# A change to a kernel

A Trainium2 kernel in raw Bass. Each change is traced through the code before it is run; then its result is given, and at the end why.

## The inputs

From the reference program:

~~~python
kernel_name = 'mk_conv_preact_d1_conv_nchw256_r2_0708f7'
_drawn_inputs = setup_inputs
def setup_inputs(seed: int=0):
    np.random.seed(seed)
    _w = jnp.asarray
    def _rec_inputs():
        import jax
        import jax.numpy as jnp
        _gk = jax.random.key(seed)
        x = 7.22e-05 + 1 * jax.random.normal(jax.random.fold_in(_gk, 1), (32, 128, 32, 32), jnp.float32)
        return x
    x = _rec_inputs()
    def _L0_conv_setup():
        import jax, jax.numpy as jnp
        import numpy as np
        EPS = 1e-05
        def _bn(x, gamma, beta, axes, ch_shape):
            mean = jnp.mean(x, axis=axes, keepdims=True)
            var = jnp.var(x, axis=axes, keepdims=True)
            xn = (x - mean) * jax.lax.rsqrt(var + EPS)
            return xn * gamma.reshape(ch_shape) + beta.reshape(ch_shape)
        key = jax.random.key(seed)
        ks = jax.random.split(key, 5)
        b, d, n1, n2 = (32, 128, 32, 32)
        k_dim, h, v = (16, 4, 32)
        n = n1 * n2
        m = n
        std_kv = 1.0 / np.sqrt(d)
        std_q = 1.0 / np.sqrt(d * k_dim)
        return {'x': jax.random.normal(ks[0], (b, d, n1, n2), jnp.float32), 'Wq': jax.random.normal(ks[1], (k_dim * h, d), jnp.float32) * std_q, 'Wk': jax.random.normal(ks[2], (k_dim, d), jnp.float32) * std_kv, 'Wv': jax.random.normal(ks[3], (v, d), jnp.float32) * std_kv, 'E': jax.random.normal(ks[4], (n, m, k_dim), jnp.float32), 'gamma_v': jnp.ones((m,), jnp.float32), 'beta_v': jnp.zeros((m,), jnp.float32), 'gamma_q': jnp.ones((k_dim,), jnp.float32), 'beta_q': jnp.zeros((k_dim,), jnp.float32)}
    _L0_conv_all = _L0_conv_setup()
    _L0_conv_in = {k: v for k, v in _L0_conv_all.items() if k in ('Wq', 'Wk', 'Wv', 'E', 'gamma_v', 'beta_v', 'gamma_q', 'beta_q')}
    del _L0_conv_all
    return {'x': x, 'L0_conv_Wq': _L0_conv_in['Wq'], 'L0_conv_Wk': _L0_conv_in['Wk'], 'L0_conv_Wv': _L0_conv_in['Wv'], 'L0_conv_E': _L0_conv_in['E'], 'L0_conv_gamma_v': _L0_conv_in['gamma_v'], 'L0_conv_beta_v': _L0_conv_in['beta_v'], 'L0_conv_gamma_q': _L0_conv_in['gamma_q'], 'L0_conv_beta_q': _L0_conv_in['beta_q']}
def setup_inputs(seed=0):
    import zlib
    import numpy as np
    out = dict(_drawn_inputs(seed))
    spreads = {'L0_conv_gamma_v': (1.0, 0.2),
     'L0_conv_beta_v': (0.0, 0.1),
     'L0_conv_gamma_q': (1.0, 0.2),
     'L0_conv_beta_q': (0.0, 0.1)}
    factors = {'L0_conv_Wk': 8.0}
    for name, (base, spread) in spreads.items():
        noise = np.random.default_rng([zlib.crc32(name.encode()), seed]).standard_normal(out[name].shape)
        drawn = base * np.exp(spread * noise) if base else spread * noise
        out[name] = jnp.asarray(drawn.astype(out[name].dtype))
    for name, factor in factors.items():
        out[name] = (out[name] * factor).astype(out[name].dtype)
    return out
~~~

## The kernel

This version passes the check below. Parts that the changes do not touch are left out, as marked.

~~~python
import concourse.bass as bass
from concourse import mybir
from contextlib import ExitStack
def lambda_conv_kernel(nc: bass.Bass, x, Wq, Wk, Wv, E, gamma_v, beta_v, gamma_q, beta_q, out):
    f32 = mybir.dt.float32
    f32r = mybir.dt.float32r
    ALU = mybir.AluOpType
    ACT = mybir.ActivationFunctionType
    AX = mybir.AxisListType
    P = 128
    B, C, H, W = x.shape
    D = C
    J = H * W // D
    N = H * W
    KD = Wk.shape[0]
    NH = Wq.shape[0] // KD
    V = Wv.shape[0]
    A = P // V
    G = B // A
    BV = B * V
    BH = B * NH
    QC, KC = KD * NH, KD
    PC = QC + KC + V
    TN = P // KD
    TILES = N // TN
    PAIRS = TILES // 2
    HALF = P // 2
    BANK = 512
    MJ = J // 2
    BC = BV // 2
    NP = 7
    PLAIN = 3
    PPB = 4
    BLOCKS = PAIRS // PPB
    GROUPS = PAIRS // 2
    GN = 4 * TN
    QT = 4
    GB = 4
    SLOTS = 3 * GB
    MAIN = 2 * GB
    BATCHES = [(0, 1), (1, 1), (2, 2), (4, 2), (6, 2)] + [(b, GB) for b in range(2 * GB, B, GB)]
    ACT_NORMED, ACT_BATCHES = 4, 3
    QS = 3
    V_PARTS = (range(0, 2), range(2, J))
    GN_C = C // 32
    EPS = 1e-5
    ctx = ExitStack()
    def sb(name, shape, dt=f32, stack=ctx):
        return stack.enter_context(nc.sbuf_tensor(name, shape, dt))
    with ctx:
# ... lines 51 to 137 left out
        pos = sb("pos", [P, 2, 2, BV])
        ps_a = ctx.enter_context(nc.psum_tensor("ps_a", [P, 2, BV], f32))
        ps_b = ctx.enter_context(nc.psum_tensor("ps_b", [P, 2, BV], f32))
        q_dram = nc.dram_tensor("q_dram", (C, A, J * KD, G * NH), f32).ap()
        bank_a, bank_b, bank_c = ps_a[:, 0, 0:BANK], ps_a[:, 0, BANK:BV], ps_a[:, 1, 0:BANK]
        bank_d = ps_a[:, 1, BANK:BV]
# ... lines 144 to 147 left out
        V_HI_SLOT = [0, 2, 3, 1, 4, 6, 5]
        B12_HI_SLOT, B12_LO_SLOT = 1, 6
        FIRST_SLOTS = ((0, 1, 2, 3), (4, 5, 6, 0), (1, 2, 3, 4))
        def raw_block(t, half, col):
            return t[:, half * MJ:(half + 1) * MJ, col * BC:(col + 1) * BC]
        def value_raw(i):
            return (raw_block(v_nat, 0, 0), t_raw[:, 1], t_raw[:, 0], raw_block(v_nat, 0, 1),
                    raw_block(v_nat, 1, 0), t_raw[:, 2], raw_block(v_nat, 1, 1))[i]
        def value_lo(i):
            return (raw_block(b_lo, 0, 0), t_lo[:, 1], t_lo[:, 0], raw_block(b_lo, 0, 1),
                    raw_block(b_lo, 1, 0), t_lo[:, 2], raw_block(b_lo, 1, 1))[i]
        def value_hi(i):
            return v_hi[:, V_HI_SLOT[i]]
        def e_block(tile, half):
            return e_nat[:, tile * TN:(tile + 1) * TN, half * MJ * KD:(half + 1) * MJ * KD
                         ].rearrange("p n (j k) -> p j n k", j=MJ)
        def e_source(i):
            return (e_block(0, 0), s_buf[:, 1], s_buf[:, 0], e_block(1, 0),
                    e_block(0, 1), e_block(1, 1), e_block(0, 1))[i]
        def first_block(n):
            return e_block(n % 2, n // 2)
        BANK_OF = ((bank_a, bank_a, bank_b, bank_a, bank_c, bank_a, bank_b),
                   (bank_d, bank_a, bank_b, bank_a, bank_c, bank_a, bank_b))
        STARTS = ((True, False, True, False, True, False, False), (True, True, True, False, True, False, False))
        BANKS = ((bank_a, 0, 0), (bank_b, 0, 1), (bank_c, 1, 0), (bank_d, 1, 1))
        ACDB, DACB = (0, 2, 3, 1), (3, 0, 2, 1)
        FINISH = (ACDB, ACDB, DACB)
        STOPS = (False, False, False, False, True, True, True)
        def x_in(s):
            return x_main[:, s] if s < MAIN else x_more[:, s - MAIN]
        def slots(k):
            b, count = BATCHES[k]
            return slice(b % SLOTS, b % SLOTS + count)
        def sem(name):
            return ctx.enter_context(nc.semaphore(name))
# ... lines 183 to 242 left out
        product_done = sem("product_done")
        evacuated = sem("evacuated")
        q_blk_loaded = [sem(f"q_blk_loaded{i}") for i in range(2)]
        q_diag_ready = sem("q_diag_ready")
        queried = sem("queried")
        res_loaded = sem("res_loaded")
        res_added = sem("res_added")
        res_stored = sem("res_stored")
# ... lines 251 to 257 left out
        def _(sp):
            def load_x(b, i):
                sp.dma_start(x_in(i), x_v[:, bass.ds(b, 1), :]).then_inc(x_loaded[i], 16)
            def held(value):
                return value if isinstance(value, int) else sp.snap(value)
            def load_e(p, tile):
                n = held(p * (2 * TN) + tile * TN)
                sp.dma_start(e_nat[:, tile * TN:(tile + 1) * TN], e_v[:, bass.ds(n, TN), :]).then_inc(e_loaded[tile], 16)
            def next_e(p):
                sp.wait_ge(e_lo_ready, p * NP + NP - 1)
                load_e(p + 1, 1)
                sp.wait_ge(e_lo_ready, p * NP + NP)
                load_e(p + 1, 0)
            def load_q(m, buf):
                sp.dma_start(q_blk[:, buf * QT:(buf + 1) * QT, :].rearrange("p c (a f) -> p (c a) f", a=A),
                             q_dram_v[:, bass.ds(held(m * (QT * A)), QT * A), :]).then_inc(q_blk_loaded[buf], 16)
            def load_res(grp, half):
                at = held(grp * GN)
                for a in range(A):
                    sp.dma_start(res[a * V:(a + 1) * V, :, half, :],
                                 x_q[:, a * G * NH:(a + 1) * G * NH, bass.ds(at, GN)]).then_inc(res_loaded, 16)
            def store_res(grp, half, begin=0, end=GN, rows=range(G * NH)):
                at = held(grp * GN + begin)
                for a in range(A):
                    sp.dma_start(out_q[:, a * G * NH + rows.start:a * G * NH + rows.stop, bass.ds(at, end - begin)],
                                 res[a * V:(a + 1) * V, rows.start:rows.stop, half, begin:end]).then_inc(res_stored, 16)
            def store_q(a):
                sp.wait_ge(proj_read, 8 * a + 8)
                sp.dma_start(q_dram[:, a], q_nat[:, a % QS].rearrange("p j k g h -> p (j k) (g h)")
                             ).then_inc(q_stored[a % QS], 16)
# ... lines 288 to 318 left out
            next_e(2)
            sp.wait_ge(q_diag_ready, 2)
            load_q(2, 0)
            sp.wait_ge(res_added, 2)
            store_res(0, 0)
            def even_loads(p, grp, half):
                next_e(p)
                sp.wait_ge(res_added, p)
                store_res(grp - 1, 1 - half)
            def odd_loads(p, grp, half, queries=True):
                next_e(p)
                sp.wait_ge(res_stored, grp * (16 * A))
                load_res(grp + 1, 1 - half)
                if queries:
                    sp.wait_ge(q_diag_ready, p + 1)
                    load_q(grp + 2, half)
            odd_loads(3, 1, 1)
            sp.wait_ge(queried, PPB)
            with sp.Fori(1, BLOCKS - 1) as blk:
                for half in range(2):
                    even_loads(blk * PPB + 2 * half, blk * 2 + half, half)
                    odd_loads(blk * PPB + 2 * half + 1, blk * 2 + half, half)
            even_loads(PAIRS - 4, GROUPS - 2, 0)
            odd_loads(PAIRS - 3, GROUPS - 2, 0, queries=False)
            even_loads(PAIRS - 2, GROUPS - 1, 1)
            sp.wait_ge(res_added, PAIRS - 1)
            store_res(GROUPS - 1, 1, 0, 2 * TN)
            sp.wait_ge(res_added, PAIRS)
            store_res(GROUPS - 1, 1, 2 * TN, GN, range(0, G * NH // 2))
            sp.wait_ge(res_added, PAIRS + 1)
            store_res(GROUPS - 1, 1, 2 * TN, GN, range(G * NH // 2, G * NH))
            sp.wait_ge(res_stored, (GROUPS + 2) * 16 * A)
        @block.gpsimd
        def _(pool):
            steps = [0]
            def link(ins):
                steps[0] += 1
                ins.then_inc(pool_step, 1)
                pool.wait_ge(pool_step, steps[0])
            pool.memset(ident[:], 0.0).then_inc(memsets, 1)
            pool.memset(group_avg[:], 1.0 / (4 * GN_C)).then_inc(memsets, 1)
            pool.memset(row_mask[:], 1.0).then_inc(memsets, 1)
            pool.memset(ones[:], 1.0).then_inc(consts, 1)
            pool.memset(inv_p[:], 1.0 / (P * 2 * A)).then_inc(consts, 1)
            pool.memset(minus_half[:], -0.5).then_inc(consts, 1)
            pool.wait_ge(memsets, 3)
            pool.affine_select(out=ident[:], in_=ident[:], compare_op=ALU.not_equal, fill=1.0, base=0,
# ... lines 366 to 378 left out
            def norm_images(k):
# ... lines 380 to 390 left out
                for i in range(sl.start, sl.stop):
                    xi = x_in(i)
                    pool.tensor_scalar(xi, xi, gn_rstd[:, i:i + 1], gn_bias[:, i:i + 1],
                                       ALU.mult, ALU.add).then_inc(x_normed, 1)
            def shift_keys(a):
                pool.wait_ge(key_spread_ready, a + 1)
                pool.tensor_tensor(keys[:, :, :, a], keys[:, :, :, a], key_spread[:].unsqueeze(1).to_broadcast([P, J, G, KD]),
                                   ALU.subtract).then_inc(keys_shifted, 1)
            def sum_keys(a):
                pool.wait_ge(keys_exp, a + 1)
                if a > 0:
                    pool.wait_ge(exp_summed, a)
                link(pool.tensor_tensor(level[:], keys[:, 0:4, :, a], keys[:, 4:8, :, a], ALU.add))
                link(pool.tensor_tensor(level[:, 0:2], level[:, 0:2], level[:, 2:4], ALU.add))
                of_a = exp_sum[:].rearrange("p (g a k) -> p g a k", a=A, k=KD)[:, :, a]
                pool.tensor_tensor(of_a, level[:, 0], level[:, 1], ALU.add).then_inc(exp_summed, 1)
            def values_rstd(part):
                js = slice(V_PARTS[part].start, V_PARTS[part].stop)
                pool.wait_ge(v_var_ready, part + 1)
                pool.tensor_tensor(v_rstd[:, js], v_var[:, js], minus_half[:, js], ALU.pow).then_inc(v_rstd_ready, 1)
            def first_lo(n):
                pool.wait_ge(e_hi_ready, n + 1 if n < 3 else NP)
                pool.tensor_tensor(e_lo[:, FIRST_SLOTS[0][n]], first_block(n), e_hi[:, FIRST_SLOTS[0][n]].bitcast(f32),
                                   ALU.subtract).then_inc(e_lo_ready, 1 if n < 3 else 4)
            def queries_rstd():
                pool.wait_ge(q_var_ready, 1)
                pool.tensor_tensor(q_tmp[:, 1:2], q_tmp[:, 0:1], minus_half[:, 0:1], ALU.pow).then_inc(q_rstd_ready, 1)
            def e_sums(p, first=False):
                pool.wait_ge(e_loaded[1], p * 16 + 16)
                if not first:
                    pool.wait_ge(e_lo_ready, p * NP - NP + 3)
                pool.tensor_tensor(s_buf[:, 0], e_block(1, 0), e_block(1, 1), ALU.add).then_inc(s_ready, 1)
                pool.wait_ge(s_ready, p * 4 - 4 * PLAIN + 1)
                pool.wait_ge(e_loaded[0], p * 16 + 16)
                pool.tensor_tensor(s_buf[:, 1], s_buf[:, 0], e_block(0, 0), ALU.subtract).then_inc(s_ready, 1)
                a21 = e_block(1, 0)
                pool.tensor_tensor(a21, e_block(0, 0), a21, ALU.subtract).then_inc(s_ready, 1)
            def e_last_sum(p):
                pool.wait_ge(e_lo_ready, p * NP + 5)
                pool.wait_ge(s_ready, p * 4 - 4 * PLAIN + 2)
                a12 = e_block(0, 1)
                pool.tensor_tensor(a12, a12, s_buf[:, 1], ALU.subtract).then_inc(s_ready, 1)
# ... lines 433 to 453 left out
            def pair(p):
                e_sums(p + 1)
                e_last_sum(p + 1)
# ... lines 457 to 465 left out
        def _(act):
            act.wait_ge(w_transposed, 1)
            nc.scalar.activation(w_cols[:], ps_a[:, 0, 0:PC], ACT.Copy).then_inc(w_ready, 1)
            def read_xt(b, i, first):
                act.wait_ge(x_transposed, b + 1)
                if not (first and i < 2):
                    act.wait_ge(projected, b - 1)
                nc.scalar.activation(x_t[:, i % 2], ps_a[:, i % 2], ACT.Copy).then_inc(xt_ready, 1)
            def read_proj(b, a, i, slot):
                act.wait_ge(projected, b + 1)
                pr = ps_b[:, i % 2].rearrange("p (j f) -> p j f", f=P)
                nc.scalar.activation(v_nat[:, :, i * P + a * V:i * P + (a + 1) * V],
                                     pr[:, :, QC + KC:PC], ACT.Copy).then_inc(values_read, 1)
                nc.scalar.activation(keys[:, :, i, a],
                                     pr[:, :, QC:QC + KC], ACT.Copy)
                nc.scalar.activation(q_nat[:, slot, :, :, i, :],
                                     pr[:, :, 0:QC].rearrange("p j (k h) -> p j k h", h=NH),
                                     ACT.Copy).then_inc(proj_read, 1)
            def exp_keys(a):
                act.wait_ge(keys_shifted, a + 1)
                nc.scalar.activation(keys[:, :, :, a], keys[:, :, :, a], ACT.Exp).then_inc(keys_exp, 1)
            def first_hi(p, n):
                if n < 2:
                    act.wait_ge(e_loaded[n], p * 16 + 16)
                if (p, n) in ((1, 3), (2, 0)):
                    act.wait_ge(half_done, 1)
                if (p, n) in ((2, 1), (2, 2)):
                    act.wait_ge(first_summed, 4)
                if (p, n) == (2, 3):
                    act.wait_ge(half_done, 2)
                ins = nc.scalar.activation(e_hi[:, FIRST_SLOTS[p][n]], first_block(n), ACT.Copy)
                ins.then_inc(e_hi_ready, 1 if n < 3 else 4)
# ... lines 498 to 512 left out
            def first_values_hi(c):
                nc.scalar.activation(v_hi[:, c, 0], v_nat[:, 0, c * BC:(c + 1) * BC], ACT.Identity, bias=v_shift[:, 0:1],
                                     scale=v_scale[:, 0:1]).then_inc(v_hi_first if c == 0 else v_hi_ready, 1)
            def values_hi(j):
                s = (0, 4)[j // MJ]
                nc.scalar.activation(v_hi[:, s:s + 2, j % MJ], v_nat[:, j].rearrange("p (c v) -> p c v", c=2), ACT.Identity,
                                     bias=v_shift[:, j:j + 1], scale=v_scale[:, j:j + 1]).then_inc(v_hi_ready, 1)
            def normalise(j):
                act.wait_ge(v_hi_ready, j + 1)
                nc.scalar.activation(v_nat[:, j], v_nat[:, j], ACT.Identity, bias=v_shift[:, j:j + 1],
                                     scale=v_scale[:, j:j + 1]).then_inc(v_normed_act, 1)
            def t_hi(i, n):
                act.wait_ge(t_ready, n)
                nc.scalar.activation(value_hi(i), value_raw(i), ACT.Copy).then_inc(t_hi_ready, 1)
            def norm_image(b, k):
                act.wait_ge(gn_biased, k + 1)
                xi = x_in(b)
                nc.scalar.activation(xi, xi, ACT.Identity, bias=gn_bias[:, b:b + 1], scale=gn_rstd[:, b:b + 1]
                                     ).then_inc(x_normed_act, 1)
# ... lines 532 to 576 left out
            def norm_queries(p, i, part):
                if part.start == 0:
                    if i % 2 == 0:
                        act.wait_ge(q_blk_loaded[i // 2], (p // PPB) * 16 + 16)
                    if i % 2 == 0 and not (isinstance(p, int) and p == 0):
                        act.wait_ge(queried, p)
                of = q_blk[:, (i % 4) * 2:(i % 4) * 2 + 2].rearrange("p t f -> p (t f)")
                to = q_diag[:, i % 2].rearrange("p t (f n) -> p n (t f)", n=TN)
                for n in part:
                    ins = nc.scalar.activation(to[:, n], of, ACT.Identity, bias=q_shift_n[:, n:n + 1], scale=q_scale_n[:, n:n + 1])
                if part.stop == TN:
                    ins.then_inc(q_diag_ready, 1)
            ALL = range(0, TN)
            PARTS = (range(0, 2), range(2, 4), range(4, 5), range(5, 6), range(6, 7), range(7, 8))
            def pair(p, i, last):
                split_hi(p, 6)
                if last:
                    norm_queries(p, i, ALL)
                else:
                    for n in range(NP - 1):
                        norm_queries(p, i, PARTS[n])
                        split_hi(p + 1, n)
# ... lines 599 to 623 left out
        def _(dve):
            steps = [0]
            def link(ins):
                steps[0] += 1
                ins.then_inc(dve_step, 1)
                dve.wait_ge(dve_step, steps[0])
# ... lines 630 to 649 left out
            def gn_finish(k):
                dve.wait_ge(gn_summed, k + 1)
                nc.vector.tensor_reduce(gn_out[:, slots(k)], gn_ps[:, 0:12 * BATCHES[k][1]].rearrange("p (b n s) -> p b s n", n=4, s=3),
                                        AX.X, ALU.add).then_inc(gn_read, 1)
            def value_stats(a, at, images=range(G), js=range(J)):
                dve.wait_ge(values_read, 8 * a + images.stop)
                for j in js:
                    of_a = v_nat[:, j].rearrange("p (g a v) -> p g a v", a=A, v=V)[:, images.start:images.stop, a]
                    ins = nc.vector.bn_stats(v_stats[:, j, at], of_a)
                return ins
            def some_query_stats(a, ks):
                dve.wait_ge(proj_read, 8 * a + 8)
                for k in ks:
                    ins = nc.vector.bn_stats(q_stats[:, k, a], q_nat[:, a % QS, :, k].rearrange("p j g h -> p j (g h)"))
                return ins
            def split_lo(p, i):
                dve.wait_ge(e_hi_ready, p * NP + i + 1)
                nc.vector.tensor_tensor(e_lo[:, i], e_source(i), e_hi[:, i].bitcast(f32),
                                        ALU.subtract).then_inc(e_lo_ready, 1)
            def first_lo(p, n):
                if (p, n) == (1, 0):
                    dve.wait_ge(e_lo_ready, NP)
                dve.wait_ge(e_hi_ready, p * NP + (n + 1 if n < 3 else NP))
                nc.vector.tensor_tensor(e_lo[:, FIRST_SLOTS[p][n]], first_block(n), e_hi[:, FIRST_SLOTS[p][n]].bitcast(f32),
                                        ALU.subtract).then_inc(e_lo_ready, 1 if n < 3 else 4)
            def value_split_lo(i):
                nc.vector.tensor_tensor(value_lo(i), value_raw(i), value_hi(i).bitcast(f32),
                                        ALU.subtract).then_inc(v_lo_ready, 1)
            def t_split_lo(i, n):
                dve.wait_ge(t_hi_ready, n)
                nc.vector.tensor_tensor(value_lo(i), value_raw(i), value_hi(i).bitcast(f32),
                                        ALU.subtract).then_inc(t_lo_ready, 1)
            def keys_max(a):
                dve.wait_ge(proj_read, 8 * a + 8)
                if a > 0:
                    dve.wait_ge(key_max_turned, a)
                link(nc.vector.tensor_tensor(top_level[:], keys[:, 0:4, :, a], keys[:, 4:8, :, a], ALU.max))
                link(nc.vector.tensor_tensor(top_level[:, 0:2], top_level[:, 0:2], top_level[:, 2:4], ALU.max))
                nc.vector.tensor_tensor(key_max[:], top_level[:, 0], top_level[:, 1], ALU.max).then_inc(key_max_ready, 1)
            def keys_top(a):
                dve.wait_ge(key_max_turned, a + 1)
                link(nc.vector.tensor_reduce(key_top[:], turned_ps, AX.X, ALU.max))
                if a > 0:
                    dve.wait_ge(key_top_spread, a)
                nc.vector.tensor_scalar(key_diag[:], ident[:], key_top[:], None, ALU.mult).then_inc(key_diag_ready, 1)
            def copy_key_top(a):
                dve.wait_ge(key_top_spread, a + 1)
                if a > 0:
                    dve.wait_ge(keys_shifted, a)
                nc.vector.tensor_copy(key_spread[:].rearrange("p g k -> p (g k)"), spread_ps).then_inc(key_spread_ready, 1)
            def group(a):
                value_stats(a, a)
                keys_max(a)
# ... lines 703 to 754 left out
            def evacuate_head(p, odd):
                dve.wait_ge(product_done, p * NP - PLAIN * NP + 1)
                ins = nc.vector.tensor_tensor(head[:], BANK_OF[odd][0], content[:, 0:BC], ALU.add)
                if odd:
                    for t in range(2):
                        ins = nc.vector.tensor_tensor(pos[:, odd, t, BC:BV], bank_d, content[:, BC:BV], ALU.add)
                ins.then_inc(evacuated, 1)
            def evacuate_a(p, n, to, plus):
                dve.wait_ge(product_done, p * NP - PLAIN * NP + n)
                nc.vector.tensor_tensor(to, bank_a, plus, ALU.add).then_inc(evacuated, 1)
            left, right = slice(0, BC), slice(BC, BV)
            def evacuate_u2(p, odd):
                if odd:
                    dve.wait_ge(evacuated, p * NP + 1)
                evacuate_a(p, 2, pos[:, odd, 0, right], pos[:, odd, 0, right] if odd else content[:, right])
            def evacuate_u3(p, odd):
                if odd:
                    dve.wait_ge(evacuated, p * NP + 1)
                evacuate_a(p, 4, pos[:, odd, 1, right], pos[:, odd, 1, right] if odd else content[:, right])
            def evacuate_c22(p, odd):
                dve.wait_ge(evacuated, p * NP + 3)
                nc.vector.tensor_tensor(pos[:, odd, 1, right], bank_b, pos[:, odd, 1, right], ALU.add).then_inc(evacuated, 1)
            def evacuate_c11(p, odd):
                dve.wait_ge(product_done, p * NP - PLAIN * NP + 5)
                dve.wait_ge(evacuated, p * NP + 1)
                nc.vector.tensor_tensor(pos[:, odd, 0, left], bank_c, head[:], ALU.add).then_inc(evacuated, 1)
            def evacuate_c21(p, odd):
                if odd:
                    dve.wait_ge(evacuated, p * NP + 1)
                evacuate_a(p, 6, pos[:, odd, 1, left], head[:] if odd else content[:, left])
            def evacuate_c12(p, odd):
                dve.wait_ge(product_done, p * NP - PLAIN * NP + 7)
                dve.wait_ge(evacuated, p * NP + 2)
                nc.vector.tensor_tensor(pos[:, odd, 0, right], bank_b, pos[:, odd, 0, right], ALU.add).then_inc(evacuated, 1)
            def evacuate_first(p):
                for n, (bank, t, col) in enumerate(BANKS[n] for n in FINISH[p]):
                    cols = (left, right)[col]
                    dve.wait_ge(first_summed, p * 4 + n + 1)
                    if n == 0 and p > 1:
                        dve.wait_ge(queried, p - 1)
                    nc.vector.tensor_tensor(pos[:, p % 2, t, cols], bank, content[:, cols], ALU.add
                                            ).then_inc(evacuated, 4 if n == 0 else 1)
            def add_out(p):
                if p % 2 == 0:
                    dve.wait_ge(res_loaded, max(p // 2 + 1, 2) * (16 * A))
                dve.wait_ge(queried, p + 1)
                r = res[:, :, (p // 2) % 2, (p % 2) * 2 * TN:(p % 2 + 1) * 2 * TN].rearrange("v f (t n) -> v f t n", t=2)
                s = ps_b[:, 0, 0:BANK].rearrange("v (t f n) -> v f t n", t=2, n=TN)
                nc.vector.tensor_tensor(r, s, r, ALU.add).then_inc(res_added, 1)
            def add_group(p, half):
                dve.wait_ge(res_loaded, p * (8 * A) + 16 * A)
                dve.wait_ge(queried, p + 2)
                r = res[:, :, half].rearrange("v f (t n) -> v f t n", t=4)
                s = ps_b[:, 0].rearrange("v (t f n) -> v f t n", t=4, n=TN)
                nc.vector.tensor_tensor(r, s, r, ALU.add).then_inc(res_added, 2)
            def add_half(p, half):
                dve.wait_ge(queried, p + 1 + half)
                rows = slice(half * G * NH // 2, (half + 1) * G * NH // 2)
                r = res[:, :, (p // 2) % 2, (p % 2) * 2 * TN:(p % 2 + 1) * 2 * TN].rearrange("v f (t n) -> v f t n", t=2)
                s = ps_b[:, 0, half * BANK:(half + 1) * BANK].rearrange("v (t f n) -> v f t n", t=2, n=TN)
                nc.vector.tensor_tensor(r[:, rows], s[:, rows], r[:, rows], ALU.add).then_inc(res_added, 1)
            def lam_scale():
                dve.wait_ge(lam_summed, 1)
                for a in range(A):
                    rows = slice(a * V, a * V + KD)
                    ins = nc.vector.reciprocal(inv_sum[rows], sum_ps[rows])
                link(ins)
                dve.wait_ge(lam_zeroed, 1)
                for a in range(A):
                    rows = slice(a * V, a * V + KD)
                    nc.vector.tensor_tensor(lam_diag[rows].rearrange("p (g a v) -> p a g v", a=A, v=V)[:, a],
                                            lam_ps[rows].rearrange("p (g v) -> p g v", v=V),
                                            inv_sum[rows].unsqueeze(2).to_broadcast([KD, G, V]), ALU.mult
                                            ).then_inc(lam_masked, G // A)
            def query_moments():
                dve.wait_ge(q_stats_done, A)
                sets = q_stats[:].rearrange("p k a (e s) -> p k (a e) s", s=3)
                link(nc.vector.tensor_tensor(sets[:, :, :, 0], sets[:, :, :, 1], sets[:, :, :, 1], ALU.mult))
                link(nc.vector.tensor_reduce(q_sum[:], sets.rearrange("p k n s -> p k s n"), AX.X, ALU.add))
                link(nc.vector.scalar_tensor_tensor(q_sq[:], q_sum[:, :, 2], 1.0 / (G * J * NH // 2), q_sum[:, :, 0], ALU.mult, ALU.add))
                nc.vector.tensor_copy(q_in[:, 0], q_sum[:, :, 1].unsqueeze(1).to_broadcast([P, TN, KD]))
                nc.vector.tensor_copy(q_in[:, 1], q_sq[:].unsqueeze(1).to_broadcast([P, TN, KD])).then_inc(q_moments, 1)
            def query_affine():
                dve.wait_ge(q_averaged, 1)
                link(nc.vector.tensor_copy(q_out[:], q_ps))
                link(nc.vector.tensor_tensor(q_tmp[:, 2:3], q_out[:, 0:1], q_out[:, 0:1], ALU.mult))
                link(nc.vector.tensor_tensor(q_tmp[:, 0:1], q_out[:, 1:2], q_tmp[:, 2:3], ALU.subtract))
                nc.vector.tensor_scalar(q_tmp[:, 0:1], q_tmp[:, 0:1], EPS, None, ALU.add).then_inc(q_var_ready, 1)
                dve.wait_ge(q_rstd_ready, 1)
                link(nc.vector.tensor_tensor(q_scale[:], q_tmp[:, 1:2], gam_q[:], ALU.mult))
                link(nc.vector.tensor_tensor(q_tmp[:, 3:4], q_out[:, 0:1], q_scale[:], ALU.mult))
                link(nc.vector.tensor_tensor(q_shift[:], bet_q[:], q_tmp[:, 3:4], ALU.subtract))
                nc.vector.tensor_scalar(q_scale_n[:], row_mask[:], q_scale[:], None, ALU.mult)
                nc.vector.tensor_scalar(q_shift_n[:], row_mask[:], q_shift[:], None, ALU.mult).then_inc(q_affine, 1)
            value_stats(A - 1, A - 1, range(G - 2))
            def affine(part):
                js = slice(V_PARTS[part].start, V_PARTS[part].stop)
                dve.wait_ge(params_loaded, 16 * (2 + 2 * TN))
                dve.wait_ge(v_rstd_ready, part + 1)
                link(nc.vector.tensor_tensor(v_scale[:, js], v_rstd[:, js], gam_v[:, js], ALU.mult))
                link(nc.vector.tensor_tensor(v_tmp[:, js], v_mv[:, js, 0], v_scale[:, js], ALU.mult))
                nc.vector.tensor_tensor(v_shift[:, js], bet_v[:, js], v_tmp[:, js], ALU.subtract).then_inc(v_affine, 1)
            for part, js in enumerate(V_PARTS):
                link(value_stats(A - 1, A, range(G - 2, G), js))
# ... lines 859 to 866 left out
            def normalise(j):
                dve.wait_ge(v_affine, 1)
                dve.wait_ge(v_hi_ready, j + 1)
                nc.vector.tensor_scalar(v_nat[:, j], v_nat[:, j], v_scale[:, j:j + 1], v_shift[:, j:j + 1],
                                        ALU.mult, ALU.add).then_inc(v_normed, 1)
            keys_max(A - 1)
            normalise(0)
# ... lines 874 to 939 left out
            evacuate_u2(PLAIN, 1)
            def pair(p, i, first=False, last=False):
                odd = i % 2
                if not first:
                    evacuate_c12(p - 1, 1 - odd)
                split_lo(p, 6)
                evacuate_head(p, odd)
                if last:
                    add_out(p - 1)
                elif not odd:
                    add_group(p - 2, 1 - i // 2)
                evacuate_u2(p, odd)
                if not last:
                    split_lo(p + 1, 0)
                    split_lo(p + 1, 1)
                evacuate_u3(p, odd)
                evacuate_c22(p, odd)
                if not last:
                    split_lo(p + 1, 2)
                evacuate_c11(p, odd)
                if not last:
                    split_lo(p + 1, 3)
                evacuate_c21(p, odd)
                if not last:
                    split_lo(p + 1, 4)
                    split_lo(p + 1, 5)
# ... lines 966 to 969 left out
            evacuate_c11(PLAIN, 1)
            split_lo(PPB, 1)
            split_lo(PPB, 2)
            evacuate_c21(PLAIN, 1)
            for n in range(3, NP - 2):
                split_lo(PPB, n)
            evacuate_c12(PLAIN, 1)
            split_lo(PPB, NP - 2)
            for i in range(PPB):
                pair(PPB + i, i, first=(i == 0))
            with dve.Fori(2, BLOCKS - 1) as blk:
                for i in range(PPB):
                    pair(blk * PPB + i, i)
            for i in range(PPB):
                pair((BLOCKS - 1) * PPB + i, i, last=(i == PPB - 1))
            add_half(PAIRS - 1, 0)
            evacuate_c12(PAIRS - 1, 1)
            add_half(PAIRS - 1, 1)
        @block.tensor
        def _(pe):
            def warm(count):
                for n in range(count):
                    nc.tensor.transpose(ps_a[:, 1, 0:P], ident[:], ident[:])
            pe.wait_ge(consts, 6)
            warm(12)
            def gn_average(k, reads):
                pe.wait_ge(gn_stats, k + 1)
                if reads:
                    pe.wait_ge(proj_read, reads)
                nc.tensor.matmul(gn_ps[:, 0:12 * BATCHES[k][1]], group_avg[:],
                                 bn6[:, slots(k)].rearrange("p b h e s -> p (b h e s)"), start=True, stop=True).then_inc(gn_summed, 1)
            def transpose_image(b, i):
                if b < ACT_NORMED:
                    pe.wait_ge(x_normed_act, b + 1)
                else:
                    pe.wait_ge(x_normed, b + 1 - ACT_NORMED)
                if b >= 2:
                    pe.wait_ge(xt_ready, b - 1)
                for j in range(J):
                    ins = nc.tensor.transpose(ps_a[:, i % 2, j * C:(j + 1) * C], x_in(b % SLOTS)[:, j * D:(j + 1) * D], ident[:])
                ins.then_inc(x_transposed, 1)
            def project(b, i):
                pe.wait_ge(xt_ready, b + 1)
                if b in AVERAGE_AT:
                    pe.wait_ge(gn_read, AVERAGE_AT[b] + 1)
                if b >= 2:
                    pe.wait_ge(proj_read, b - 1)
                for j in range(J):
                    ins = nc.tensor.matmul(ps_b[:, i % 2, j * P:j * P + PC], x_t[:, i % 2, j * C:(j + 1) * C], w_cols[:],
                                           start=True, stop=True)
                ins.then_inc(projected, 1)
            def turn_key_max(a, reads):
                pe.wait_ge(key_max_ready, a + 1)
                pe.wait_ge(proj_read, reads)
                nc.tensor.transpose(turned_ps, key_max[:].rearrange("p g k -> p (g k)"), ident[:]).then_inc(key_max_turned, 1)
            def spread_key_top(a):
                pe.wait_ge(ones_ready, 1)
                pe.wait_ge(key_diag_ready, a + 1)
                nc.tensor.matmul(spread_ps, ones_sq[:], key_diag[:], start=True, stop=True).then_inc(key_top_spread, 1)
            gn_average(0, 0)
            pe.wait_ge(weights_loaded, 16 * 3)
            nc.tensor.transpose(ps_a[:, 0, 0:PC], w_rows[:], ident[0:PC, 0:PC]).then_inc(w_transposed, 1)
            warm(4)
            pe.wait_ge(gn_read, 1)
# ... lines 1034 to 1036 left out
            AVERAGE_AT = {1: 3, 3: 4}
            for k in range(5, len(BATCHES)):
                AVERAGE_AT[4 * (k - 5) + 5] = k
            TURNED_AT, SPREAD_AT = {14: 0, 26: 1, 30: 2}, {15: 0, 27: 1, 31: 2}
# ... lines 1041 to 1060 left out
            warm(30)
            def lambda_part(part):
                if part == 0:
                    pe.wait_ge(keys_exp, A)
                    pe.wait_ge(v_normed, 2)
                else:
                    pe.wait_ge(v_normed_act, (0, 2, 4, 5)[part])
                if part == A - 1:
                    pe.wait_ge(v_normed, 3)
# ... lines 1070 to 1076 left out
            def sum_lambdas():
                pe.wait_ge(exp_summed, A)
                for g in range(G):
                    for a in range(A):
                        ins = nc.tensor.matmul(sum_ps[a * V:a * V + KD, g:g + 1],
                                               exp_sum[:, (g * A + a) * KD:(g * A + a + 1) * KD], ones[:], start=True, stop=True)
                ins.then_inc(lam_summed, 1)
            def spread_content():
                pe.wait_ge(same_k_ready, 1)
                pe.wait_ge(lam_masked, G)
                for s in range(B // TN):
                    cols = slice(s * TN * V, (s + 1) * TN * V)
                    ins = nc.tensor.matmul(ps_b[:, 1, cols], same_k[:], lam_diag[:, cols], start=True, stop=True)
                ins.then_inc(lam_spread, 1)
            def average_queries():
                pe.wait_ge(q_moments, 1)
                pe.wait_ge(lam_masked, G)
                pe.wait_ge(content_ready, 1)
                for s in range(2):
                    ins = nc.tensor.matmul(q_ps[:, s:s + 1], q_in[:, s].rearrange("p n k -> p (n k)"), inv_p[:],
                                           start=True, stop=True)
                ins.then_inc(q_averaged, 1)
            EVACUATED_BEFORE = ((-1, 1, 0, 2, -2, 3, 4), (-1, -1, 0, 2, -2, 3, 4))
            def plain_sums(p, j, passes, last=False, only=None):
                half, slots_of = j // MJ, FIRST_SLOTS[p]
                order = FINISH[p] if j == J - 1 or p == 0 else FINISH[p - 1]
                for at, (bank, tile, col) in enumerate(BANKS[n] for n in order):
# ... lines 1104 to 1108 left out
                    elif j >= MJ and p < 2 - col:
                        lo = (first_b21_lo, first_b22_lo)[col][:, j % MJ]
                    else:
                        lo = b_lo[:, j, col * BC:(col + 1) * BC]
                    slot = slots_of[2 * half + tile]
                    if p > 0 and j == 0:
                        pe.wait_ge(evacuated, p * NP - NP + (4, 5, 6, 7)[at])
                    for n, (e, v) in enumerate(((e_hi, hi), (e_lo, hi), (e_hi, lo))):
                        if n in passes:
                            ins = nc.tensor.matmul(bank, e[:, slot, j % MJ].rearrange("p n k -> p (n k)"), v,
                                                   start=(j == 0 and n == 0), stop=(j == J - 1 and n == 2),
                                                   skip_group_check=True)
                    if last:
                        ins.then_inc(first_summed, 1)
                return ins
            def product(p, odd, i, first=False, js=range(MJ)):
                pe.wait_ge(e_lo_ready, p * NP + i + 1)
                pe.wait_ge(evacuated, p * NP + (EVACUATED_BEFORE[odd][i] if i or not first else 4 - NP))
                if first and i in (1, 2, 3, 5):
                    pe.wait_ge(t_lo_ready, {1: 1, 2: 2, 3: 3, 5: 4}[i])
                hi, lo = value_hi(i), value_lo(i)
                for j in js:
                    for n, (e, v) in enumerate(((e_hi, hi), (e_lo, hi), (e_hi, lo))):
                        ins = nc.tensor.matmul(BANK_OF[odd][i], e[:, i, j].rearrange("p n k -> p (n k)"), v[:, j],
                                               start=(STARTS[odd][i] and j == 0 and n == 0),
                                               stop=(STOPS[i] and j == MJ - 1 and n == 2), skip_group_check=True)
                if js.stop == MJ:
                    ins.then_inc(product_done, 1)
            def query_images(odd, bank, groups=range(G)):
                for t in range(2):
                    for g in groups:
                        for a in range(A):
                            cols = slice((g * A + a) * V, (g * A + a + 1) * V)
                            to = bank * BANK + (t * G + g) * V
                            ins = nc.tensor.matmul(ps_b[a * V:(a + 1) * V, 0, to:to + V], pos[:, odd, t, cols],
                                                   q_diag[:, odd, t, (a * G + g) * V:(a * G + g + 1) * V], start=True, stop=True)
                return ins
            def query(p, first=False):
                pe.wait_ge(evacuated, p * NP + NP)
                pe.wait_ge(q_diag_ready, p + 1)
                if not first:
                    pe.wait_ge(res_added, p)
                query_images(p % 2, 0).then_inc(queried, 1)
            def query_group(p, apart=False):
                pe.wait_ge(evacuated, p * NP + 2 * NP)
                pe.wait_ge(q_diag_ready, p + 2)
                pe.wait_ge(res_added, p)
                query_images(0, 0)
                if apart:
                    product(p + 2, 0, 1)
                query_images(1, 1).then_inc(queried, 2)
            def query_half(p, half):
                pe.wait_ge(evacuated, p * NP + NP - 1 + half)
                pe.wait_ge(q_diag_ready, p + 1)
                pe.wait_ge(res_added, p)
                query_images(p % 2, half, range(half * G // 2, (half + 1) * G // 2)).then_inc(queried, 1)
            pe.wait_ge(e_lo_ready, 2)
            for j in range(J):
                if j == 0:
                    pe.wait_ge(v_hi_first, 1)
                    plain_sums(0, j, (0, 1), only=(0, 1))
                if j == MJ:
                    pe.wait_ge(e_lo_ready, NP)
                pe.wait_ge(v_hi_ready, j + 1)
                plain_sums(0, j, (0, 1), only=(2, 3) if j == 0 else None)
                if j == 1:
                    turn_key_max(A - 1, B)
                if j == 2:
                    spread_key_top(A - 1)
                if j >= MJ:
                    lambda_part(j - MJ)
# ... lines 1180 to 1207 left out
            def pairs(p):
                product(p, 0, 0)
                query_group(p - 2)
                for i in range(1, NP):
                    product(p, 0, i)
                for i in range(NP):
                    product(p + 1, 1, i)
            for i in range(NP):
                product(PLAIN, 1, i, first=True)
            with pe.Fori(2, GROUPS - 1) as grp:
                pairs(grp * 2)
            product(PAIRS - 2, 0, 0)
            query_group(PAIRS - 4, apart=True)
            for i in range(2, NP):
                product(PAIRS - 2, 0, i)
            product(PAIRS - 1, 1, 0)
            query(PAIRS - 2)
            for i in range(1, NP - 1):
                product(PAIRS - 1, 1, i)
            product(PAIRS - 1, 1, NP - 1, js=range(0, MJ // 2))
            query_half(PAIRS - 1, 0)
            product(PAIRS - 1, 1, NP - 1, js=range(MJ // 2, MJ))
            query_half(PAIRS - 1, 1)
_INS = ["x", "L0_conv_Wq", "L0_conv_Wk", "L0_conv_Wv", "L0_conv_E", "L0_conv_gamma_v", "L0_conv_beta_v",
        "L0_conv_gamma_q", "L0_conv_beta_q"]
def kernel(**inputs):
    import numpy as _np
    import concourse.bacc as _bacc
    from concourse import mybir as _mybir
    from concourse.bass_utils import run_bass_kernel_spmd as _run
    nc = _bacc.Bacc("TRN2", target_bir_lowering=False, num_devices=1)
    arrays, args = {}, []
    for name in _INS:
        a = _np.ascontiguousarray(inputs[name])
        arrays[f"in_{name}"] = a
        args.append(nc.dram_tensor(f"in_{name}", a.shape, _mybir.dt.from_np(a.dtype), kind="ExternalInput").ap())
    shape = arrays["in_x"].shape
    args.append(nc.dram_tensor("out_dram", shape, _mybir.dt.float32, kind="ExternalOutput").ap())
    lambda_conv_kernel(nc, *args)
    r = _run(nc, [arrays], core_ids=[0])
    return r.results[0]["out_dram"]
~~~

## The check

Each version is built for the chip and then run in the instruction-level simulator with its race detector on. The run must end, and the outputs must be finite and agree with the reference within bounds. A version can fail by a data race, a semaphore race, a deadlock, NaN or inf, wrong values, a read of memory that it has not written, or a refusal by the build. The simulator fills memory that was never written with NaN and refuses most reads of bytes that still belong to an earlier tile. The race detector takes semaphore waits and drains, with what follows from them, as order. Queue order serves between TensorE's matmuls and transposes, except in the row-tile case below; on another engine it does not order a compute instruction's write after an earlier compute instruction's read, whatever the distance. It also counts as data races, when nothing orders them, two engines on one PSUM bank and 32-partition quadrant, reads included; two matmuls from different row tiles of one tiling mode into one bank and quadrant; and two Pool instructions in which different Q7 cores both read or both write the same 16 partitions, the cores being counted from each operand's start partition. A wait on an engine's compute instruction covers its earlier compute instructions. Most reads of SBUF or PSUM bytes last written under another tensor's name are refused, padding included.

## Change 1, to the kernel above

~~~diff
--- before.py
+++ after.py
@@ -346,8 +346,10 @@
             sp.wait_ge(res_added, PAIRS)
             store_res(GROUPS - 1, 1, 2 * TN, GN, range(0, G * NH // 2))
             sp.wait_ge(res_added, PAIRS + 1)
-            store_res(GROUPS - 1, 1, 2 * TN, GN, range(G * NH // 2, G * NH))
-            sp.wait_ge(res_stored, (GROUPS + 2) * 16 * A)
+            store_res(GROUPS - 1, 1, 2 * TN, GN, range(G * NH // 2, 3 * G * NH // 4))
+            sp.wait_ge(res_added, PAIRS + 2)
+            store_res(GROUPS - 1, 1, 2 * TN, GN, range(3 * G * NH // 4, G * NH))
+            sp.wait_ge(res_stored, (GROUPS + 3) * 16 * A)
         @block.gpsimd
         def _(pool):
             steps = [0]
@@ -807,12 +809,19 @@
                 r = res[:, :, half].rearrange("v f (t n) -> v f t n", t=4)
                 s = ps_b[:, 0].rearrange("v (t f n) -> v f t n", t=4, n=TN)
                 nc.vector.tensor_tensor(r, s, r, ALU.add).then_inc(res_added, 2)
-            def add_half(p, half):
-                dve.wait_ge(queried, p + 1 + half)
-                rows = slice(half * G * NH // 2, (half + 1) * G * NH // 2)
+            LAST_GROUPS = (range(0, G // 2), range(G // 2, 3 * G // 4), range(3 * G // 4, G))
+            def add_part(p, part):
+                dve.wait_ge(queried, p + 1 + part)
+                groups = LAST_GROUPS[part]
+                rows = slice(groups.start * NH, groups.stop * NH)
                 r = res[:, :, (p // 2) % 2, (p % 2) * 2 * TN:(p % 2 + 1) * 2 * TN].rearrange("v f (t n) -> v f t n", t=2)
-                s = ps_b[:, 0, half * BANK:(half + 1) * BANK].rearrange("v (t f n) -> v f t n", t=2, n=TN)
+                s = ps_b[:, part // 2, (part % 2) * BANK:(part % 2 + 1) * BANK].rearrange("v (t f n) -> v f t n", t=2, n=TN)
                 nc.vector.tensor_tensor(r[:, rows], s[:, rows], r[:, rows], ALU.add).then_inc(res_added, 1)
+            def evacuate_last(p, part):
+                dve.wait_ge(product_done, p * NP - PLAIN * NP + 7 + part)
+                dve.wait_ge(evacuated, p * NP + (2, 7)[part])
+                to = pos[:, p % 2, 0, right][:, part * (BC // 2):BC]
+                nc.vector.tensor_tensor(to, (bank_b, bank_d[:, 0:BC // 2])[part], to, ALU.add).then_inc(evacuated, 1)
             def lam_scale():
                 dve.wait_ge(lam_summed, 1)
                 for a in range(A):
@@ -982,9 +991,11 @@
                     pair(blk * PPB + i, i)
             for i in range(PPB):
                 pair((BLOCKS - 1) * PPB + i, i, last=(i == PPB - 1))
-            add_half(PAIRS - 1, 0)
-            evacuate_c12(PAIRS - 1, 1)
-            add_half(PAIRS - 1, 1)
+            add_part(PAIRS - 1, 0)
+            evacuate_last(PAIRS - 1, 0)
+            evacuate_last(PAIRS - 1, 1)
+            add_part(PAIRS - 1, 1)
+            add_part(PAIRS - 1, 2)
         @block.tensor
         def _(pe):
             def warm(count):
@@ -1121,7 +1132,7 @@
                     if last:
                         ins.then_inc(first_summed, 1)
                 return ins
-            def product(p, odd, i, first=False, js=range(MJ)):
+            def product(p, odd, i, first=False, js=range(MJ), cols=slice(0, BC), to=None):
                 pe.wait_ge(e_lo_ready, p * NP + i + 1)
                 pe.wait_ge(evacuated, p * NP + (EVACUATED_BEFORE[odd][i] if i or not first else 4 - NP))
                 if first and i in (1, 2, 3, 5):
@@ -1129,8 +1140,9 @@
                 hi, lo = value_hi(i), value_lo(i)
                 for j in js:
                     for n, (e, v) in enumerate(((e_hi, hi), (e_lo, hi), (e_hi, lo))):
-                        ins = nc.tensor.matmul(BANK_OF[odd][i], e[:, i, j].rearrange("p n k -> p (n k)"), v[:, j],
-                                               start=(STARTS[odd][i] and j == 0 and n == 0),
+                        ins = nc.tensor.matmul(BANK_OF[odd][i][:, cols] if to is None else to,
+                                               e[:, i, j].rearrange("p n k -> p (n k)"), v[:, j, cols],
+                                               start=((STARTS[odd][i] or to is not None) and j == js.start and n == 0),
                                                stop=(STOPS[i] and j == MJ - 1 and n == 2), skip_group_check=True)
                 if js.stop == MJ:
                     ins.then_inc(product_done, 1)
@@ -1139,8 +1151,8 @@
                     for g in groups:
                         for a in range(A):
                             cols = slice((g * A + a) * V, (g * A + a + 1) * V)
-                            to = bank * BANK + (t * G + g) * V
-                            ins = nc.tensor.matmul(ps_b[a * V:(a + 1) * V, 0, to:to + V], pos[:, odd, t, cols],
+                            to = bank % 2 * BANK + (t * G + g) * V
+                            ins = nc.tensor.matmul(ps_b[a * V:(a + 1) * V, bank // 2, to:to + V], pos[:, odd, t, cols],
                                                    q_diag[:, odd, t, (a * G + g) * V:(a * G + g + 1) * V], start=True, stop=True)
                 return ins
             def query(p, first=False):
@@ -1157,11 +1169,13 @@
                 if apart:
                     product(p + 2, 0, 1)
                 query_images(1, 1).then_inc(queried, 2)
-            def query_half(p, half):
-                pe.wait_ge(evacuated, p * NP + NP - 1 + half)
-                pe.wait_ge(q_diag_ready, p + 1)
-                pe.wait_ge(res_added, p)
-                query_images(p % 2, half, range(half * G // 2, (half + 1) * G // 2)).then_inc(queried, 1)
+            LAST_GROUPS = (range(0, G // 2), range(G // 2, 3 * G // 4), range(3 * G // 4, G))
+            def query_part(p, part):
+                pe.wait_ge(evacuated, p * NP + NP - 1 + part)
+                if part == 0:
+                    pe.wait_ge(q_diag_ready, p + 1)
+                    pe.wait_ge(res_added, p)
+                query_images(p % 2, part, LAST_GROUPS[part]).then_inc(queried, 1)
             pe.wait_ge(e_lo_ready, 2)
             for j in range(J):
                 if j == 0:
@@ -1225,9 +1239,11 @@
             for i in range(1, NP - 1):
                 product(PAIRS - 1, 1, i)
             product(PAIRS - 1, 1, NP - 1, js=range(0, MJ // 2))
-            query_half(PAIRS - 1, 0)
-            product(PAIRS - 1, 1, NP - 1, js=range(MJ // 2, MJ))
-            query_half(PAIRS - 1, 1)
+            query_part(PAIRS - 1, 0)
+            product(PAIRS - 1, 1, NP - 1, js=range(MJ // 2, MJ), cols=slice(0, BC // 2))
+            product(PAIRS - 1, 1, NP - 1, js=range(MJ // 2, MJ), cols=slice(BC // 2, BC), to=bank_d[:, 0:BC // 2])
+            query_part(PAIRS - 1, 1)
+            query_part(PAIRS - 1, 2)
 _INS = ["x", "L0_conv_Wq", "L0_conv_Wk", "L0_conv_Wv", "L0_conv_E", "L0_conv_gamma_v", "L0_conv_beta_v",
         "L0_conv_gamma_q", "L0_conv_beta_q"]
 def kernel(**inputs):
~~~

### Trace

1. The hunks, in order.
   - SP tail: the last store over rows 16:32 becomes 16:24 and 24:32. A wait `res_added >= PAIRS + 2` is added, and the final `res_stored` target becomes `(GROUPS + 3) * 16 * A`.
   - DVE helpers: `add_half` becomes `add_part` over three image groups, reading `ps_b[:, part // 2, ...]`. New `evacuate_last` adds bank_b, then half of bank_d, into `pos`.
   - DVE tail: the order is add 0, evacuate 0, evacuate 1, add 1, add 2.
   - `product`: new `cols` and `to`; the start flag now tests `j == js.start`.
   - `query_images`: `bank` 2 now reaches `ps_b[.., 1, ..]`.
   - `query_half` becomes `query_part`, with two waits for part 0 only.
   - PE tail: the second half of product 6 is split into two 256-column halves, the right one going to bank_d.

2. Constants: G=8, A=4, V=32, NH=4, TN=8, BC=512, MJ=4, NP=7, PAIRS=64, GROUPS=32. `LAST_GROUPS` is 0..3, 4..5, 6..7. For p=63, odd=1 and p*NP=441. `product_done` is offset by 21.

3. SP counts. Stores of groups 0 to 30 make 31 calls and the last group now makes 4, so 35 calls of 4 DMAs at 16 each. The target (32+3)*64 = 2240 equals 35*64. `res_added` stands at 63 after `add_out(62)`; the three `add_part` calls give 64, 65, 66. The SP waits are 63, 64, 65, 66, and the stores after the last three cover rows 0:16, 16:24 and 24:32. These are exactly the rows `groups.start * NH : groups.stop * NH` of the matching part. A later add writes rows no earlier store reads, and the pair-62 store touches only columns 0:16 of the group. Closed.

4. `product` for ordinary calls. With js=range(4), js.start is 0, so the start flag is as before, and `[:, cols]` with 0:512 is the whole bank. For i=6, `STARTS[1][6]` is False, so the call at js=range(2,4) without `to` does not start and keeps adding to bank_b. The changed j test does no harm there.

5. Arithmetic of the last product. j=0,1 are added to all 512 columns of bank_b, over product 2's sum. j=2,3 are added to columns 0:256 of bank_b. Then j=2,3 for columns 256:512 go to bank_d columns 0:256, with start on j=2, n=0. The other five matmuls there have no start and accumulate, since start set the bits of those columns after clearing the bank, as the Trainium skill's PSUM page states. `value_hi(6)` and `value_lo(6)` have shape [128, 4, 512], so `v[:, j, cols]` is [128, 256], matching the 256-column output. The sum of the two banks on 256:512 is the full product.

6. Is bank_d free? In the odd pair product 0 used it (`BANK_OF[1][0]`). `evacuate_head` reads it three times and its last instruction increments `evacuated` to 442. Product 6 waits for `evacuated >= 441 + 4`, which covers all three reads. No later DVE access of pair 63 before `evacuate_last` names bank_d. Closed by `EVACUATED_BEFORE[1][6]` = 4.

7. Could the DVE read of bank_b columns 256:512 be objectionable because no stop flag ever reached those columns? `STOPS[0]` is False, and `evacuate_head` reads that bank after product 0. Stop has no effect on the data by the PSUM page, and the matmul carries `skip_group_check=True`. Closed.

8. Evacuation values. `evacuated` reaches 447 at c21. `evacuate_last(63, 0)` waits for product_done offset 7, raised by the bank_b half whose js.stop is 4; the range(0,2) call raises nothing. It waits for `evacuated >= 443`, so u2's write of `pos[:, 1, 0, right]` is complete, and adds all of bank_b to give 448. Part 1 waits for product_done offset 8 and `evacuated >= 448`, then adds `bank_d[:, 0:256]` to right columns 256:512, giving 449. The in-place read-modify-write is therefore ordered. Each instruction has one PSUM input and one SBUF input, with an SBUF output.

9. Bank conflict between evacuate 0 and PE? While DVE reads bank_b, PE can write only bank_d. While DVE reads bank_d, PE can be in query part 1, writing ps_b[:, 0, 512:1024]. All banks differ.

10. Queries. Part 0 waits for 447, reads left columns of `pos`, and writes ps_b bank 0. Part 1 waits for 448 and reads columns (g*4+a)*32 for g=4,5, that is 512:768. For t=0 these are final after evacuate 0, and for t=1 c22 finished at 445. Evacuate 1 may run meanwhile, but it writes 768:1024 only. Part 2 waits for 449 and reads 768:1024, which is complete then.

11. Removed waits on parts 1 and 2. `q_diag_ready` 64 and `res_added` 63 were already waited by part 0 on the same PE queue. The former reader of ps_b bank 1, `add_group(60, ..)`, finished before `res_added` 63. Closed by part 0's wait.

12. Is ps_b[:, 1] free for part 2? Lines defining `content` and some PSUM views are left out. Printed users of that area are projections, whose reads PE waited for, and `spread_content`; PE later waits for `content_ready`. Even if `content` lay there, its last use in pair 63 is u3 or earlier evacuation work, before 449: c22, c11, c21 in the odd case use `pos` or `head`. Nothing printed reads it after part 2 begins except `add_part(.., 2)`.

13. Addresses. Query writes at `bank % 2 * 512 + (t*8+g)*32`; part 2 gives bank index 2, so ps_b[.., 1, (t*8+g)*32]. `add_part` part 2 reads ps_b[:, 1, 0:512] as t*256 + f*8 + n with f=24..31, which is g=6,7 at t*256+192..255. Part 1 reads f=16..23, columns 128:192 of each t, g=4,5. Every byte read was just written, on all four 32-partition groups a. The existing bank arguments 0 and 1 still give index 0 and offsets 0 and 512.

14. Add against query. `queried` is 63 after `query(62)`, then 64, 65, 66, and the DVE waits are 64, 65, 66. Add 0 reads bank 0 of ps_b while PE goes on to bank_b and bank_d. Add 1 reads bank 1 while PE may write ps_b[:, 1]. Three distinct banks separate them.

15. Deadlock? PE part 0 needs 447, which DVE's `pair` supplies before its tail. DVE add 0 needs that query. PE then runs both product halves, needing only 445. DVE evacuates twice without any further query, and this frees parts 1 and 2. Adds 1 and 2 follow. No cycle, and each semaphore used has one incrementing engine in a fixed order.

16. Weighing. No fault found. The riskiest new access is the start=True write into bank_d during pair 63, closed by product 6's wait for `evacuated` 445. Next is the reuse of ps_b[:, 1], where hidden aliases remain the small doubt. The forecast is a pass.

Verdict before the run: it passes the check (chance of passing: 93 in 100).

### Result

The version passed the check.

## Why change 1 passed

A near version failed with a data race:

~~~text
PsumBankConflict: PSUM bank conflict (core 0): DVE READ(ps_a) and the earlier PE WRITE(ps_a) both use PSUM bank 1, partitions 0-31, and nothing orders them: the earlier instruction is PE instruction #10361 and engine DVE is only synchronized with PE instructions through #10355.
Prior Instruction I-5127 :  PE Matmult out=[dt.float32@ps_a_set+768:[[2048, 128], [1, 256]]] in=[dt.float32r@b_lo_set+7936:[[8192, 128], [1, 256]], dt.float32r@e_hi_set+3456:[[3584, 128], [1, 128]]] start_tensor_calc=False stop_tensor_calc=True tile_size=(128, 128) tile_position=(0, 0)  update:S[product_done]++1
[cut]
~~~

From that version to this one:

~~~diff
--- before.py
+++ after.py
@@ -820,8 +820,7 @@
             def evacuate_last(p, part):
                 dve.wait_ge(product_done, p * NP - PLAIN * NP + 7 + part)
-                dve.wait_ge(evacuated, p * NP + 2)
-                half = slice(part * (BC // 2), (part + 1) * (BC // 2))
-                nc.vector.tensor_tensor(pos[:, p % 2, 0, right][:, half], bank_b[:, half], pos[:, p % 2, 0, right][:, half],
-                                        ALU.add).then_inc(evacuated, 1)
+                dve.wait_ge(evacuated, p * NP + (2, 7)[part])
+                to = pos[:, p % 2, 0, right][:, part * (BC // 2):BC]
+                nc.vector.tensor_tensor(to, (bank_b, bank_d[:, 0:BC // 2])[part], to, ALU.add).then_inc(evacuated, 1)
             def lam_scale():
                 dve.wait_ge(lam_summed, 1)
@@ -1134,5 +1133,5 @@
                         ins.then_inc(first_summed, 1)
                 return ins
-            def product(p, odd, i, first=False, js=range(MJ), cols=slice(0, BC)):
+            def product(p, odd, i, first=False, js=range(MJ), cols=slice(0, BC), to=None):
                 pe.wait_ge(e_lo_ready, p * NP + i + 1)
                 pe.wait_ge(evacuated, p * NP + (EVACUATED_BEFORE[odd][i] if i or not first else 4 - NP))
@@ -1142,6 +1141,7 @@
                 for j in js:
                     for n, (e, v) in enumerate(((e_hi, hi), (e_lo, hi), (e_hi, lo))):
-                        ins = nc.tensor.matmul(BANK_OF[odd][i][:, cols], e[:, i, j].rearrange("p n k -> p (n k)"), v[:, j, cols],
-                                               start=(STARTS[odd][i] and j == 0 and n == 0),
+                        ins = nc.tensor.matmul(BANK_OF[odd][i][:, cols] if to is None else to,
+                                               e[:, i, j].rearrange("p n k -> p (n k)"), v[:, j, cols],
+                                               start=((STARTS[odd][i] or to is not None) and j == js.start and n == 0),
                                                stop=(STOPS[i] and j == MJ - 1 and n == 2), skip_group_check=True)
                 if js.stop == MJ:
@@ -1242,5 +1242,5 @@
             query_part(PAIRS - 1, 0)
             product(PAIRS - 1, 1, NP - 1, js=range(MJ // 2, MJ), cols=slice(0, BC // 2))
-            product(PAIRS - 1, 1, NP - 1, js=range(MJ // 2, MJ), cols=slice(BC // 2, BC))
+            product(PAIRS - 1, 1, NP - 1, js=range(MJ // 2, MJ), cols=slice(BC // 2, BC), to=bank_d[:, 0:BC // 2])
             query_part(PAIRS - 1, 1)
             query_part(PAIRS - 1, 2)
~~~

The fragile place is DVE's first tail evacuation, which reads `bank_b` while PE is still computing the right half of product 6. The call that keeps it right is `product(..., cols=slice(BC // 2, BC), to=bank_d[:, 0:BC // 2])`.

In the near version both halves went to `bank_b`. The message names a PE write at `ps_a_set+768` over 256 columns. That is columns 256:512 of `bank_b`, PSUM bank 1, with `stop_tensor_calc=True`, so it is the last right-half matmul. DVE was synchronized through #10355 and the write is #10361, six later: two values of j times three passes. The DVE read is cut from the message; it is likely `evacuate_last` part 0, whose `product_done` wait covers only the left half. Disjoint columns do not help: the check and the Trainium skill's PSUM page both work by bank and quadrant.

Now the right half lands in `bank_d`. It is free because product 6 waits for `evacuated` 445, and `evacuate_head` finished reading it at 442. The `start` on `j == js.start` overwrites old sums. Part 0 now adds all of `bank_b`, so both parts write `pos` columns 768:1024, and the wait `(2, 7)[part]` orders them at 448.

On a chip. No chip run of this version is shown, and a pass in the simulator leaves that open.

The trace in hindsight. The forecast was right. Step 9 decided it: `bank_b` is read while PE writes only `bank_d`. Steps 5, 6 and 8 carry the sums, the reuse and the `pos` order.

Slips that change nothing:
- Step 12, "its last use in pair 63 is u3 or earlier": true but loose. Odd u2 and u3 add `pos`; the last use of `content` is `evacuate_head`, 442.
- Step 15, "needing only 445": `product` also waits for `e_lo_ready` 448, already met by the range(0, 2) call.
- Step 15, "each semaphore used has one incrementing engine": both Pool and DVE increment `e_lo_ready`.

Step 12 rested on left-out definitions of `content` and some PSUM views. The pass settles that doubt about `ps_b[:, 1]` for the checker.

To carry over. When a change splits a PSUM result by columns so that one half is evacuated while TensorE still computes the other, check that the two halves lie in different banks, that the second bank's old readers are waited for, and that its first matmul starts a new sum.
